# A change to a kernel

A Trainium2 kernel in raw Bass. Each change is traced through the code before it is run; then its result is given, and at the end why.

## The inputs

The reference program's inputs, by name, type and shape:

~~~text
L0_attn_a_X: float32 [8, 256, 128]
L0_attn_a_Wq: float32 [128, 256]
L0_attn_a_Wk: float32 [128, 256]
L0_attn_a_Wv: float32 [128, 256]
L0_attn_a_Wo: float32 [256, 128]
L0_attn_a_lambda_q1: float32 [16, 8]
L0_attn_a_lambda_k1: float32 [16, 8]
L0_attn_a_lambda_q2: float32 [16, 8]
L0_attn_a_lambda_k2: float32 [16, 8]
L0_attn_a_rms_scale: float32 [16]
L0_attn_b_Wq: float32 [128, 128]
L0_attn_b_Wk: float32 [128, 128]
L0_attn_b_Wv: float32 [128, 128]
L0_attn_b_Wo: float32 [128, 128]
L0_ffn_fc1_A: float32 [32, 128, 64]
L0_ffn_fc1_B: float32 [32, 64, 512]
L0_ffn_fc2_A: float32 [32, 512, 64]
L0_ffn_fc2_B: float32 [32, 64, 128]
L0_ffn_fc1_logits: float32 [32]
L0_ffn_fc2_logits: float32 [32]
~~~

## The kernel

This version passes the check below. Parts that the changes do not touch are left out, as marked.

~~~python
from contextlib import ExitStack
import numpy as np
import concourse.bass as bass
from concourse import mybir
F32 = mybir.dt.float32
BF16 = mybir.dt.bfloat16
I32 = mybir.dt.int32
ALU = mybir.AluOpType
ACT = mybir.ActivationFunctionType
AX = mybir.AxisListType.X
P = 128
SEQS, SEQ, D = 8, 256, 128
TILES = SEQS * SEQ // P
FIRST = 1
TPS = SEQ // P
HEADS, DH = 16, 8
DV = 2 * DH
ROOT_OF_INV_DV = 0.25
MAPS = 2 * HEADS
F = 512
FCH = F // P
PRIMS, R = 32, 64
KR = PRIMS * R // P
LN_EPS = 1e-5
RMS_EPS = 1e-5
LIN_EPS = 1e-12
LAMBDA_INIT = 0.8
SCALE = float(1.0 / np.sqrt(DH))
NEG = -1e30
LOWEST = -3e38
TERMS = 6
Q_COMP, K_COMP = (1, 0, 2), (4, 5, 3)
COMPS, K0_AGAIN = 6, 6
WINDOWS = ((0, 5), (0, 4), (1, 3))
SHIFT_ROWS = 2
TILE_ROWS = 64
SROWS = TERMS * DH
XROWS = SROWS + SHIFT_ROWS
GMAPS = 16
HMAPS = GMAPS // 2
GROUPS = SEQS * MAPS // GMAPS
UMAPS = 4
UNITS = SEQS * MAPS // UMAPS
UPG = GMAPS // UMAPS
UPS = MAPS // UMAPS
SLOTS = 16
BANKS_U = 3
PROBS = 4
L_SHIFT, L_EXP, L_PV, L_OT, L_VAUG = 4, 6, 8, 9, 5
L_DEN, L_DIFF, L_SQ, L_MS, L_ROOT, L_NORM, L_OPT, L_OPROJ, L_STAT = 16, 17, 19, 19, 20, 21, 22, 23, 23
def live(index, count):
    return not isinstance(index, int) or 0 <= index < count
def past(value):
    return not isinstance(value, int) or value > 0
def hybrid_kernel(nc, X, Wq, Wk, Wv, Wo, lq1, lk1, lq2, lk2, rms_scale, bWq, bWk, bWv, bWo,
                  fc1_A, fc1_B, fc2_A, fc2_B, fc1_logits, fc2_logits, out):
    x_tiles = X.rearrange("b (t p) d -> p (b t) d", p=P)
    out_tiles = out.rearrange("b (t p) d -> p (b t) d", p=P)
    parts_dram = nc.dram_tensor("qk_parts", (SEQS, 2, COMPS + 1, P, SEQ), BF16, kind="Internal").ap()
    with ExitStack() as ctx:
        def sb(name, shape, dt=F32):
            return ctx.enter_context(nc.sbuf_tensor(name, shape, dt))
        def sem(name):
            return ctx.enter_context(nc.semaphore(name))
        ps = ctx.enter_context(nc.psum_tensor("ps", [P, 8, 512], F32))
# ... lines 66 to 95 left out
        lg_sum = sb("lg_sum", [P, 2])
        lg_inv = sb("lg_inv", [P, 2])
        mix = sb("mix", [P, 2, PRIMS])
        mix_col = sb("mix_col", [P, 2, KR])
        w1 = sb("w1", [P, F])
        w2 = sb("w2", [P, FCH, D])
        values = sb("values", [P, TILES, HEADS, DV + 1])
        xn1 = sb("xn1", [P, 2, TPS, D])
        xnT1 = sb("xnT1", [P, 2, SEQ])
        qk_parts = sb("qk_parts_sb", [P, 2, 2, COMPS, SEQ], BF16)
        qk_rest = sb("qk_rest", [P, 2, 2, 512])
        a1T = sb("a1T", [P, KR, P])
        a2T = sb("a2T", [P, 4, F])
        stacks = sb("stacks", [P, 4, 2, HMAPS, SEQ], BF16)
        arena = sb("arena", [P, 20992])
        def carve(at, shape, dt=F32, parts=P):
            n = int(np.prod(shape))
            words = n if dt == F32 else n // 2
            ap = arena[0:parts, at:at + words]
            if dt != F32:
                ap = ap.bitcast(dt)
            names = "abcdef"[:len(shape)]
            if len(shape) > 1:
                ap = ap.rearrange(f"p ({' '.join(names)}) -> p {' '.join(names)}",
                                  **{k: s for k, s in zip(names[1:], shape[1:])})
            return ap, at + words
# ... lines 122 to 126 left out
        rowmax, at = carve(at, (2, TPS, GMAPS))
        shift, at = carve(at, (2, SHIFT_ROWS, SEQ), BF16, GMAPS)
        probs, at = carve(at, (PROBS, BANKS_U, 512))
        ot_sb, at = carve(at, (2, SEQ))
        o_sb, at = carve(at, (2, TPS, MAPS, DV + 1))
        rden, at = carve(at, (TPS, MAPS))
# ... lines 133 to 138 left out
        oT, at = carve(at, (TPS, 2, P))
        def part_of(u, side, part):
            return qk_parts[:, u, :, (Q_COMP, K_COMP)[side][part], :]
        def halves(ap):
            return ap.rearrange("p (h t) -> p h t", h=2)
        def stack_rows(slot, side, half, n):
            return stacks[TILE_ROWS * half:TILE_ROWS * half + n, slot, side]
        junk_columns = iter(range(16))
        def load_log_exp(act):
            nc.scalar.preload_act_table_set("natural_log_exp_and_others")
        def load_table(act, function):
            column = next(junk_columns)
            nc.scalar.activation(junk[:, column:column + 1], eps[:], function)
        def fill_ones(slot, filled):
            pair = float(np.array([0x3F803F80], np.uint32).view(np.float32)[0])
            k = stacks[:, slot, 1].rearrange("p m t -> p (m t)").bitcast(F32)
            nc.gpsimd.memset(k, pair).then_inc(filled, 1)
        x_in = [sem(f"x_in{i}") for i in range(4)]
        w_in = sem("w_in")
# ... lines 158 to 171 left out
        xT_done = sem("xT_done")
        xnT_done = sem("xnT_done")
        proj_done = sem("proj_done")
        wqk_done = sem("wqk_done")
        high_done = sem("high_done")
        rest_done = sem("rest_done")
        mid_done = sem("mid_done")
        low_done = sem("low_done")
        v_done = sem("v_done")
        parts_out = [sem(f"parts_out{i}") for i in range(2)]
        stack_in = [sem(f"stack_in{i}") for i in range(4)]
        s_lg = sem("s_lg")
        s_lge = sem("s_lge")
        s_mix = sem("s_mix")
        lam_mul = sem("lam_mul")
        s_lam = sem("s_lam")
        s_lame = sem("s_lame")
        wbT_ps = sem("wbT_ps")
        wbT_done = sem("wbT_done")
# ... lines 191 to 193 left out
        fT_done_act = sem("fT_done_act")
        acc_done = sem("acc_done")
        w12_done = sem("w12_done")
        def load_stack(eng, g, slot):
            half = slot % 2
            seq = g // 2
            row = GMAPS * SEQ
            whole = parts_dram[seq, half]
            for w, (q_at, k_at) in enumerate(WINDOWS):
                for h in range(2):
                    src = bass.AP(whole.tensor, whole.offset + q_at * P * SEQ + h * HMAPS * SEQ,
                                  [[row, 2 * DH], [(k_at - q_at) * P * SEQ, 2], [1, HMAPS * SEQ]])
                    first = TILE_ROWS * h + 2 * DH * w
                    eng.dma_start(stacks[first:first + 2 * DH, slot].rearrange("p s m t -> p s (m t)"), src)\
                       .then_inc(stack_in[slot], 16)
        def carry_wait(eng, tick):
            eng.sem_inc(tick, 1)
# ... lines 211 to 218 left out
            carry_wait(dve, tick)
            for t in range(n):
                last = nc.vector.bn_aggr(moments_new[:, at + t, :], stats[:, at + t, :])
            last.then_inc(aggr_sem, 1)
            dve.wait_ge(aggr_sem, first + 2 * k + 1)
            nc.vector.tensor_scalar(moments[:, bass.ds(tile, n), :], moments_new[:, at:at + n, :], 1.0, None,
                                    op0=ALU.mult).then_inc(aggr_sem, 1)
        FGROUPS = 4 + KR
        X_BANK, PROJ_BANKS, ACC_BANK, FT_BANK = 0, (1, 2, 3, 7), 4, 5
        FACTORS = (((0, 1), ()), ((2,), (0,)), ((3,), (1,)), ((), (2,)), ((4, 5), (3,)), ((6, 7, 8), (4, 5, 6)),
                   ((9, 10, 11), (7, 8, 9)), ((12, 13), (10, 11)),
                   ((14, 15), (12, 13)), ((16,), (14,)), ((17,), (15,)), ((18,), (16,)), ((19,), (17,)), ((), (18, 19)))
        HEAD_SLOTS = len(FACTORS) - SEQS
        def proj_bank(b, i):
            return ps[:, PROJ_BANKS[(3 * b + i) % 4], :]
        def scaled_by_scalar(i):
            return i >= 5 and i % 2 == 1 or i >= 14
        def scaled_wait(eng, i):
            if scaled_by_scalar(i):
                eng.wait_ge(fT_done_act, sum(scaled_by_scalar(n) for n in range(i + 1)))
            else:
                eng.wait_ge(fT_done, sum(not scaled_by_scalar(n) for n in range(i + 1)))
        def scale_factors_scalar(act, slot):
            for i in FACTORS[slot][0]:
                if scaled_by_scalar(i):
                    act.wait_ge(fT_ps, i + 1)
                    if i >= 8:
                        act.wait_ge(acc_done, i - 3)
                    nc.scalar.activation(a2T[:, (i - 4) % 4, :], ps[:, FT_BANK + i % 2, :], ACT.Copy,
                                         scale=mix_col[:, 1, i - 4:i - 3]).then_inc(fT_done_act, 1)
        def scale_factors_vector(dve, slot):
            for i in FACTORS[slot][0]:
                if i < 4:
                    dve.wait_ge(fT_ps, i + 1)
                    nc.vector.tensor_tensor(
                        a1T[:, 4 * i:4 * i + 4, :],
                        ps[:, FT_BANK + i % 2, :].rearrange("p (c d) -> p c d", c=4),
                        mix_col[:, 0, 4 * i:4 * i + 4].unsqueeze(2).to_broadcast([P, 4, P]),
                        op=ALU.mult).then_inc(fT_done, 1)
                elif not scaled_by_scalar(i):
                    dve.wait_ge(fT_ps, i + 1)
                    if i >= 8:
                        dve.wait_ge(acc_done, i - 3)
                    nc.vector.tensor_scalar(a2T[:, (i - 4) % 4, :], ps[:, FT_BANK + i % 2, :],
                                            mix_col[:, 1, i - 4:i - 3], None,
                                            op0=ALU.mult).then_inc(fT_done, 1)
        def factors_tensor(pe, slot):
            def factor_transposes(i):
                if i == 0:
                    pe.wait_ge(fc1_a_in, 16)
                if i >= 4 and i % 4 == 0:
                    pe.wait_ge(fc2_a_in[i // 4 - 1], 16 * FCH)
# ... lines 271 to 280 left out
            def factor_products(i):
# ... lines 282 to 287 left out
                for j in range(4):
                    if i < 4:
                        c = 4 * i + j
                        last = nc.tensor.matmul(ps[:, ACC_BANK, :], a1T[:, c, :], b1[:, c, :],
                                                start=(c == 0), stop=(c == KR - 1))
                    else:
                        c = i - 4
                        last = nc.tensor.matmul(ps[:, ACC_BANK, j * P:(j + 1) * P], a2T[:, c % 4, j * P:(j + 1) * P],
                                                b2[:, c, :], start=(c == 0 and j == 0),
                                                stop=(c == KR - 1), skip_group_check=True)
                last.then_inc(acc_done, 1)
            ahead, behind = FACTORS[slot]
            for n in range(max(len(ahead), len(behind))):
# ... lines 301 to 304 left out
        def project_sync(sp):
# ... lines 306 to 313 left out
            def load_fc1_b(quarter):
                c = KR // 4 * quarter
                sp.dma_start(b1[:, c:c + KR // 4], fc1_B.rearrange("k r f -> (k r) f")
                             .rearrange("(c p) f -> p c f", p=P)[:, c:c + KR // 4])\
                  .then_inc(fc1_b_in[quarter], 16)
            def load_fc2_a(quarter):
                c = slice(PRIMS // 4 * quarter, PRIMS // 4 * (quarter + 1))
                for j in range(FCH):
                    sp.dma_start(a2[:, j, c], fc2_A[c, j * P:(j + 1) * P].rearrange("k p r -> p k r"))\
                      .then_inc(fc2_a_in[quarter], 16)
# ... lines 324 to 329 left out
                sp.dma_start(lam_in[:, i, :],
                             w.rearrange("h d -> (h d)").partition_broadcast(P)).then_inc(small_in, 16)
            for i in range(P // DV):
                sp.dma_start(rms_col[DV * i:DV * (i + 1), :],
                             rms_scale.rearrange("(p a) -> p a", a=1)).then_inc(rms_in, 16)
            for b in range(SEQS):
                sp.wait_ge(low_done, 2 * b + 2)
                for half in range(2):
                    sp.dma_start(parts_dram[b, half, 0:COMPS].rearrange("c p t -> p c t"),
                                 qk_parts[:, b % 2, half]).then_inc(parts_out[b % 2], 16)
                sp.dma_start(parts_dram[b, :, K0_AGAIN].rearrange("h p t -> p h t"),
                             part_of(b % 2, 1, 0)).then_inc(parts_out[b % 2], 16)
                if b < 2:
                    load_fc1_b(2 + b)
                if b == 2:
                    sp.dma_start(b2, fc2_B.rearrange("k r f -> (k r) f").rearrange("(c p) f -> p c f", p=P))\
                      .then_inc(fc2_b_in, 16)
                if b == 6:
                    sp.wait_ge(parts_out[0], 48)
                    sp.wait_ge(stacks_filled, 4)
                    load_stack(sp, 0, 0)
                if 3 <= b < 7:
                    load_fc2_a(b - 3)
                if b == 6:
                    load_stack(sp, 1, 1)
            for u in range(2):
                sp.wait_ge(parts_out[u], 48 * SEQS // 2)
        def project_gpsimd(pool):
            nc.gpsimd.memset(eps[:], LN_EPS).then_inc(eps_done, 1)
            nc.gpsimd.memset(ident[:], 0.0).then_inc(consts, 1)
            pool.wait_ge(consts, 1)
            nc.gpsimd.affine_select(out=ident[:], in_=ident[:], compare_op=ALU.not_equal, fill=1.0,
                                    base=0, pattern=[[-1, P]], channel_multiplier=1).then_inc(consts, 1)
            nc.gpsimd.memset(upto[:], 1.0)
            nc.gpsimd.memset(ones[:], 1.0)
            nc.gpsimd.memset(future[:], 0.0)
            nc.gpsimd.memset(future_bf[:], 0.0).then_inc(consts, 1)
            pool.wait_ge(consts, 3)
            nc.gpsimd.affine_select(out=upto[:], in_=upto[:], compare_op=ALU.is_ge, fill=0.0,
                                    base=0, pattern=[[1, P]], channel_multiplier=-1).then_inc(consts, 1)
            nc.gpsimd.affine_select(out=future_bf[:], in_=future_bf[:], compare_op=ALU.is_ge, fill=NEG,
                                    base=0, pattern=[[0, 2], [-1, P]], channel_multiplier=1)
            nc.gpsimd.affine_select(out=future[:], in_=future[:], compare_op=ALU.is_ge, fill=NEG,
                                    base=0, pattern=[[-1, P]], channel_multiplier=1).then_inc(consts, 1)
            nc.gpsimd.tensor_copy(ident_bf[:], ident[:]).then_inc(consts, 1)
            nc.gpsimd.memset(values[:, :, :, DV], 1.0)
            for slot in range(4):
                fill_ones(slot, stacks_filled)
            for b in range(SEQS):
                for side in range(2):
                    pool.wait_ge(mid_done, 2 * b + side + 1)
                    nc.gpsimd.tensor_tensor(part_of(b % 2, side, 2), halves(qk_rest[:, b % 2, side, :]),
                                            part_of(b % 2, side, 1), op=ALU.subtract).then_inc(low_done, 1)
        def project_scalar(act):
            act.wait_ge(eps_done, 1)
            load_log_exp(act)
            for i in range(4):
                if i == 1:
                    act.wait_ge(w_in, 16 * 3)
                    for side in range(2):
                        nc.scalar.copy(wqk[:, side].rearrange("k c (d m) -> k c d m", d=DH),
                                       wqkv[:, side].rearrange("k (c m d) -> k c d m", c=2, d=DH))\
                            .then_inc(wqk_done, 1)
                c = slice(4 * i, 4 * i + 4)
                act.wait_ge(moments_done, 4 * i + 4)
                nc.scalar.activation(log_var[:, c], moments[:, c, 1], ACT.Ln, bias=eps[:, 0:1]).then_inc(log_done, 1)
                act.wait_ge(log_done, i + 1)
                nc.scalar.activation(rstd[:, c], log_var[:, c], ACT.Exp, scale=-0.5).then_inc(rstd_done, 1)
            def columns(b):
                act.wait_ge(xT_done, b + 1)
                nc.scalar.copy(xnT1[:, b % 2, :], ps[:, X_BANK, 0:SEQ]).then_inc(xnT_done, 1)
            columns(0)
            for b in range(SEQS):
                if b + 1 < SEQS:
                    columns(b + 1)
                if b >= 2:
                    act.wait_ge(parts_out[b % 2], 48 * (b // 2))
                for side in range(2):
                    act.wait_ge(proj_done, 3 * b + side + 1)
                    nc.scalar.copy(part_of(b % 2, side, 0), halves(proj_bank(b, side))).then_inc(high_done, 1)
                act.wait_ge(proj_done, 3 * b + 3)
                for t in range(TPS):
                    last = nc.scalar.copy(values[:, TPS * b + t, :, 0:DV],
                                          proj_bank(b, 2)[:, t * 256:(t + 1) * 256]
                                          .rearrange("p (h d) -> p h d", h=HEADS))
                last.then_inc(v_done, 1)
                if b == 0:
                    for i in range(2):
                        act.wait_ge(s_lg, 2)
                        nc.scalar.activation(lg_exp[:, i, :], logits[:, i, :], ACT.Exp,
                                             bias=lg_negmax[:, i:i + 1],
                                             accum_out=lg_sum[:, i:i + 1]).then_inc(s_lge, 1)
                if b == 2:
                    act.wait_ge(s_lam, 2)
                    nc.scalar.activation(lam_exp[:], lam_sum[:], ACT.Exp).then_inc(s_lame, 1)
                if b == 4:
                    act.wait_ge(s_mix, 5)
                scale_factors_scalar(act, b)
            act.wait_ge(wbT_ps, 1)
            nc.scalar.copy(wbT[:].rearrange("p a b -> p (a b)"), ps[:, X_BANK, :]).then_inc(wbT_done, 1)
        def project_vector(dve):
            def first_moments(i):
                dve.wait_ge(x_in[i], 16)
                for t in range(4 * i, 4 * i + 4):
                    nc.vector.bn_stats(stats[:, t, :], xs[:, t, :]).then_inc(stats_done, 1)
                dve.wait_ge(stats_done, 4 * i + 4)
                for t in range(4 * i, 4 * i + 4):
                    nc.vector.bn_aggr(moments[:, t, :], stats[:, t, :]).then_inc(moments_done, 1)
            def rows(b):
                dve.wait_ge(rstd_done, b // 2 + 1)
                if b >= 2:
                    dve.wait_ge(xT_done, b - 1)
                for t in range(TPS):
                    tile = TPS * b + t
                    last = nc.vector.tensor_scalar(xn1[:, b % 2, t, :], xs[:, tile, :],
                                                   moments[:, tile, 0:1], rstd[:, tile:tile + 1],
                                                   op0=ALU.subtract, op1=ALU.mult)
                last.then_inc(xn_done, 1)
            def split(b):
                for side in range(2):
                    dve.wait_ge(high_done, 2 * b + side + 1)
                    if b >= 2:
                        dve.wait_ge(low_done, 2 * (b - 1))
                    nc.vector.tensor_tensor(
                        halves(qk_rest[:, b % 2, side, :]), halves(proj_bank(b, side)),
                        part_of(b % 2, side, 0), op=ALU.subtract).then_inc(rest_done, 1)
                for side in range(2):
                    dve.wait_ge(rest_done, 2 * b + side + 1)
                    nc.vector.tensor_copy(part_of(b % 2, side, 1), halves(qk_rest[:, b % 2, side, :]))\
                        .then_inc(mid_done, 1)
            first_moments(0)
            rows(0)
            first_moments(1)
            rows(1)
            first_moments(2)
            first_moments(3)
            dve.wait_ge(logits_in, 16 * 2)
            for i in range(2):
                nc.vector.tensor_reduce(out=lg_negmax[:, i:i + 1], in_=logits[:, i, :], axis=AX, op=ALU.max,
                                        negate=True).then_inc(s_lg, 1)
            def mixing_weights():
                dve.wait_ge(s_lge, 2)
                nc.vector.reciprocal(lg_inv[:], lg_sum[:]).then_inc(s_mix, 1)
                dve.wait_ge(s_mix, 1)
                for i in range(2):
                    nc.vector.tensor_scalar(mix[:, i, :], lg_exp[:, i, :], lg_inv[:, i:i + 1], None,
                                            op0=ALU.mult).then_inc(s_mix, 1)
                dve.wait_ge(s_mix, 3)
                for k in range(2):
                    half = slice(64 * k, 64 * k + 64)
                    nc.vector.tensor_copy(mix_col[half], mix[half].rearrange("p i (c k) -> p i c k", k=2)[:, :, :, k])\
                        .then_inc(s_mix, 1)
            def lambdas():
                dve.wait_ge(small_in, 16 * 9)
                for i in range(2):
                    nc.vector.tensor_tensor(lam_prod[:, i, :], lam_in[:, 2 * i, :], lam_in[:, 2 * i + 1, :],
                                            op=ALU.mult).then_inc(lam_mul, 1)
                for i in range(2):
                    dve.wait_ge(lam_mul, i + 1)
                    nc.vector.tensor_reduce(out=lam_sum[:, i, :],
                                            in_=lam_prod[:, i, :].rearrange("p (h d) -> p h d", d=DH),
                                            axis=AX, op=ALU.add).then_inc(s_lam, 1)
            def output_weights():
                dve.wait_ge(s_lame, 1)
                nc.vector.scalar_tensor_tensor(out=lam[:], in0=lam_exp[:, 0, :], scalar=LAMBDA_INIT,
                                               in1=lam_exp[:, 1, :], op0=ALU.add, op1=ALU.subtract)\
                    .then_inc(s_lam, 1)
                dve.wait_ge(rms_in, 16 * P // DV)
                nc.vector.tensor_scalar(wo[:], wo_raw[:], rms_col[:, 0:1], 1.0 - LAMBDA_INIT,
                                        op0=ALU.mult, op1=ALU.mult).then_inc(wo_done, 1)
            for b in range(SEQS):
# ... lines 501 to 511 left out
                if b == 4:
                    dve.wait_ge(acc_done, 4)
                    nc.vector.tensor_copy(w1[:], ps[:, ACC_BANK, :]).then_inc(w12_done, 1)
        def project_tensor(pe):
            pe.wait_ge(consts, 2)
            pe.wait_ge(wqk_done, 2)
            def transposes(b):
                pe.wait_ge(xn_done, b + 1)
                for t in range(TPS):
                    last = nc.tensor.transpose(ps[:, X_BANK, t * P:(t + 1) * P], xn1[:, b % 2, t, :], ident[:])
                last.then_inc(xT_done, 1)
            def bank_free(b, i):
                n = 3 * b + i - 4
                if n >= 0:
                    if n % 3 == 2:
                        pe.wait_ge(v_done, n // 3 + 1)
                    else:
                        pe.wait_ge(rest_done, 2 * (n // 3) + n % 3 + 1)
            transposes(0)
            for b in range(SEQS):
# ... lines 532 to 552 left out
            pe.wait_ge(wbT_done, 1)
            pe.wait_ge(rest_done, 2 * SEQS)
            pe.wait_ge(v_done, SEQS)
        vaug_done = sem("vaug_done")
# ... lines 557 to 583 left out
        S_BANK, T_BANK, O_BANK, M_BANK = 0, 3, 5, 7
        TAIL = UPS + 1
        TAIL_OUT = L_OPT - UPS
        def turns(eng, emit, amid, head):
            for it in range(UNITS // SLOTS):
                for j in range(SLOTS):
                    emit(it, j)
                    if it == 0 and j <= HEAD_SLOTS:
                        head(j)
            for j in range(L_STAT - UPS + 1):
                amid(j)
                emit(UNITS // SLOTS, j)
        def unit(it, j, lag):
            return SLOTS * it + j - lag
        def group(it, j, lag):
            return (SLOTS // UPG) * it + (j - lag) // UPG
        def seq(it, j, lag):
            return (SLOTS // UPS) * it + (j - lag) // UPS
        def shifts_before(it, j):
            return (SLOTS // UPG) * it + (j - L_SHIFT - 1) // UPG + 1
        def attend_sync(sp):
            load_stack(sp, 2, 2)
            def store_shift(g, slot):
                sp.wait_ge(shift_lo, g + 1)
                for h in range(2):
                    for part in range(SHIFT_ROWS):
                        row = TILE_ROWS * h + SROWS + part
                        sp.dma_start(stacks[row:row + 1, slot, 0],
                                     shift[HMAPS * h:HMAPS * (h + 1), slot % 2, part, :])\
                          .then_inc(shift_in[slot][h], 16)
            store_shift(0, 0)
            load_stack(sp, 3, 3)
            for it in range(GROUPS // 4 - 1):
                for k in range(4):
                    g = 4 * it + k
                    store_shift(g + 1, (k + 1) % 4)
                    sp.wait_ge(scoredT, BANKS_U * UPG * (g + 1))
                    load_stack(sp, g + 4, k)
            for g in range(GROUPS - 4, GROUPS - 1):
                store_shift(g + 1, (g + 1) % 4)
        def attend_gpsimd(pool, amid):
            def normalise(it, j):
                b = seq(it, j, L_NORM)
                if (j - L_NORM) % UPS == 0 and live(b, SEQS):
                    pool.wait_ge(root, FIRST + b + 1)
                    nc.gpsimd.tensor_tensor(
                        o_n.rearrange("p t h d -> p (t h) d"), o1.rearrange("p t h d -> p (t h) d"),
                        mrms.unsqueeze(2).to_broadcast([P, TPS * HEADS, DV]),
                        op=ALU.mult).then_inc(normed, 1)
            for started in (post, normed):
                pool.sem_inc(started, FIRST)
            def emit(it, j):
                n = unit(it, j, L_EXP)
                if live(n, UNITS):
                    r = (j - L_EXP) % PROBS
                    for s in range(BANKS_U):
# ... lines 640 to 643 left out
                        else:
                            diag = probs[:, r, s, :].rearrange("p (m q) -> p m q", m=UMAPS)
                        nc.gpsimd.affine_select(out=diag, in_=diag, compare_op=ALU.is_ge, fill=0.0, base=0,
                                                pattern=[[0, 2 if s < 2 else UMAPS], [1, P]],
                                                channel_multiplier=-1).then_inc(masked, 1)
# ... lines 649 to 668 left out
                if (j - L_DIFF) % UPS == 0 and live(b, SEQS):
# ... lines 670 to 676 left out
                    pool.wait_ge(post, FIRST + 4 * b + 3)
                    nc.gpsimd.tensor_tensor(o1, o1, o2, op=ALU.subtract).then_inc(post, 1)
            turns(pool, emit, amid, lambda slot: None)
        def attend_scalar(act, amid):
            def emit(it, j):
# ... lines 682 to 703 left out
                if live(n, UNITS):
                    r = (j - L_PV) % 2
                    act.wait_ge(pv_done, n + 1)
                    if past(n - 1):
                        act.wait_ge(ott_done, n - 1)
                    nc.scalar.copy(ot_sb[:, r, :], ps[:, O_BANK + r, 0:SEQ]).then_inc(ot_copied, 1)
                n = unit(it, j, L_OT)
                if live(n, UNITS):
# ... lines 712 to 727 left out
            def squares(it, j):
                b = seq(it, j, L_SQ)
                if (j - L_SQ) % UPS == 0 and live(b, SEQS):
                    act.wait_ge(post, FIRST + 4 * b + 4)
                    if past(b):
                        act.wait_ge(nT_done, FIRST + b)
                    nc.scalar.activation(o_n.rearrange("p t h d -> p (t h d)"),
                                         o1.rearrange("p t h d -> p (t h d)"), ACT.Square,
                                         scale=ROOT_OF_INV_DV).then_inc(sq_done, 1)
            def inverse_root(it, j):
                b = seq(it, j, L_ROOT)
                if (j - L_ROOT) % UPS == 0 and live(b, SEQS):
                    act.wait_ge(ms_raw, FIRST + b + 1)
                    nc.scalar.activation(msum, msum, ACT.Ln, bias=eps[:, 0:1]).then_inc(ms_log, 1)
                    act.wait_ge(ms_log, b + 1)
                    if past(b):
                        act.wait_ge(normed, FIRST + b)
                    nc.scalar.activation(mrms, msum, ACT.Exp, scale=-0.5).then_inc(root, 1)
            def columns(it, j):
                b = seq(it, j, L_OPT)
                if (j - L_OPT) % UPS == 0 and live(b, SEQS):
                    act.wait_ge(nT_done, FIRST + b + 1)
                    nc.scalar.copy(oT.rearrange("p a b c -> p (a b c)"), ps[:, M_BANK, :])\
                        .then_inc(oT_done, 1)
            def shift_high(it, j):
                g, k = group(it, j, L_SHIFT), (j - L_SHIFT) // UPG
                act.wait_ge(maxT_done, g + 1)
                if past(g - 1):
                    for h in range(2):
                        act.wait_ge(shift_in[(k - 2) % 4][h], 32 * (it + (k - 2) // 4 + 1))
                nc.scalar.activation(shift[:, k % 2, 0, :], ps[0:GMAPS, M_BANK, 0:SEQ], ACT.Copy,
                                     scale=-1.0).then_inc(shift_hi, 1)
            def head(slot):
                if slot < HEAD_SLOTS:
                    scale_factors_scalar(act, SEQS + slot)
                if slot == HEAD_SLOTS - 1:
                    act.wait_ge(acc_done, FGROUPS)
                    nc.scalar.copy(w2[:].rearrange("p a b -> p (a b)"), ps[:, ACC_BANK, :]).then_inc(w12_done, 1)
            turns(act, emit, amid, head)
        def attend_vector(dve, amid):
            for started in (ms_raw, resid_done, mom2_done, root):
                dve.sem_inc(started, FIRST)
            def shift_low(it, j):
                g = group(it, j, L_SHIFT)
                if (j - L_SHIFT) % UPG == 0 and live(g, GROUPS):
                    k = (j - L_SHIFT) // UPG
                    dve.wait_ge(shift_hi, g + 1)
                    nc.vector.scalar_tensor_tensor(
                        out=shift[:, k % 2, 1, :], in0=ps[0:GMAPS, M_BANK, 0:SEQ], scalar=-1.0,
                        in1=shift[:, k % 2, 0, :], op0=ALU.mult, op1=ALU.subtract).then_inc(shift_lo, 1)
            def residual(it, j):
                b = seq(it, j, L_OPROJ)
                if (j - L_OPROJ) % UPS == 0 and live(b, SEQS):
                    dve.wait_ge(oproj_done, b + 1)
                    x2 = xs[:, bass.ds(2 * b, 2), :].rearrange("p t d -> p (t d)")
                    nc.vector.tensor_tensor(x2, ps[:, M_BANK, 0:TPS * D], x2, op=ALU.add)\
                        .then_inc(resid_done, 1)
            def mean_squares(it, j):
                b = seq(it, j, L_MS)
                if (j - L_MS) % UPS == 0 and live(b, SEQS):
                    dve.wait_ge(sq_done, b + 1)
                    if past(b):
                        dve.wait_ge(root, FIRST + b)
                    nc.vector.tensor_reduce(out=msum, in_=o_n.rearrange("p t h d -> p (t h) d"), axis=AX,
                                            op=ALU.add).then_inc(ms_raw, 1)
            def emit(it, j):
                n = unit(it, j, 0)
                if live(n, UNITS):
# ... lines 796 to 808 left out
                    nc.vector.tensor_reduce(
                        out=rowmax[:, gs, 1, UMAPS * uu:UMAPS * (uu + 1)],
                        in_=ps[:, S_BANK + 1:S_BANK + 3, :].rearrange("p b (m k) -> p (b m) k", m=2),
                        axis=AX, op=ALU.max).then_inc(maxed, 2)
                    mean_squares(it, j)
                else:
# ... lines 815 to 828 left out
            def head(slot):
                if slot < HEAD_SLOTS:
                    scale_factors_vector(dve, SEQS + slot)
                if slot == HEAD_SLOTS:
                    scaled_wait(dve, FGROUPS - 1)
                    nc.vector.memset(ps[:, O_BANK:O_BANK + 2, 0:SEQ], 0.0).then_inc(cleared, 1)
            turns(dve, emit, amid, head)
        def attend_tensor(pe, amid):
            pe.sem_inc(nT_done, FIRST)
            def scores_wait(it, j, s):
                n = unit(it, j, 0)
                slot = j // UPG % 4
                if live(n, UNITS):
                    if s == 0 and j % UPG == 0:
                        pe.wait_ge(stack_in[slot], 16 * 2 * len(WINDOWS) * (it + 1))
                    if past(n):
                        pe.wait_ge(maxed, BANKS_U * (n - 1) + s + 1)
# ... lines 846 to 860 left out
            def score_masks(it, j):
                if live(unit(it, j, 0), UNITS):
                    for s in range(1, BANKS_U):
                        bank = ps[:, S_BANK + s, :]
                        nc.tensor.matmul(bank.rearrange("p (m k) -> p m k", m=2)[:, :, P:SEQ], ident_bf[:],
                                         future_bf[:], start=False, stop=True,
                                         skip_group_check=True).then_inc(scored, 1)
            def shifted_wait(it, j, s):
                n = unit(it, j, L_EXP)
                jj = j - L_EXP
                if live(n, UNITS):
                    if s == 0 and jj % 2 == 0:
                        pe.wait_ge(shift_in[jj // UPG % 4][jj % UPG // 2], 32 * (it + jj // SLOTS + 1))
                    if past(BANKS_U * n + s - 1):
                        pe.wait_ge(exp_done, BANKS_U * n + s - 1)
                    if n == 0 and s == 1:
                        pe.wait_ge(w12_done, 2)
# ... lines 878 to 981 left out
            def transposes_copied(it, j):
                n = unit(it, j, L_OT)
                n = min(n, UNITS) if isinstance(n, int) else n
                if past(n):
                    pe.wait_ge(o_copied, n)
            def output_projection(it, j):
                b = seq(it, j, L_OPROJ)
                if (j - L_OPROJ) % UPS == 0 and live(b, SEQS):
                    pe.wait_ge(oT_done, b + 1)
                    transposes_copied(it, j)
                    for t in range(TPS):
                        for c in range(2):
                            last = nc.tensor.matmul(ps[:, M_BANK, t * D:(t + 1) * D], oT[:, t, c, :],
                                                    wo[:, c, :], start=(c == 0), stop=(c == 1))
                    last.then_inc(oproj_done, 1)
            def head(slot):
                if slot < HEAD_SLOTS:
                    factors_tensor(pe, SEQS + slot)
            turns(pe, emit, amid, head)
        BT = 4
        BLOCKS = TILES // BT
        SPB = BT // TPS
# ... lines 1004 to 1008 left out
        def feed_sems(tag):
            return {k: sem(f"{tag}_{k}") for k in "log rstd ln xn xT xnT up gelu down res st mom stored".split()}
        F1, F2 = feed_sems("f1"), feed_sems("f2")
        def block_log(act, S, *blocks):
            for k in blocks:
                c = slice(BT * k, BT * k + BT)
                nc.scalar.activation(log_var[:, c], moments[:, c, 1], ACT.Ln, bias=eps[:, 0:1]).then_inc(S["log"], 1)
        def block_rstd(act, S, *blocks):
            for k in blocks:
                c = slice(BT * k, BT * k + BT)
                act.wait_ge(S["log"], k + 1)
                nc.scalar.activation(rstd[:, c], log_var[:, c], ACT.Exp, scale=-0.5).then_inc(S["rstd"], 1)
        def block_shift(dve, S, *blocks):
            for k in blocks:
                c = slice(BT * k, BT * k + BT)
                dve.wait_ge(S["rstd"], k + 1)
                nc.vector.scalar_tensor_tensor(out=shift_ln[:, c], in0=moments[:, c, 0], scalar=-1.0,
                                               in1=rstd[:, c], op0=ALU.mult, op1=ALU.mult).then_inc(S["ln"], 1)
        def normed_rows(act, out_tile, tile):
            return nc.scalar.activation(out_tile, xs[:, tile, :], ACT.Identity, bias=shift_ln[:, bass.ds(tile, 1)],
                                        scale=rstd[:, bass.ds(tile, 1)])
        def feed_rows_scalar(act, S, k):
            act.wait_ge(S["ln"], k + 1)
            if k >= 2:
                act.wait_ge(S["xT"], k - 1)
            for t in range(BT):
                last = normed_rows(act, f_xn[:, k % 2, t, :], BT * k + t)
            last.then_inc(S["xn"], 1)
        def feed_columns_scalar(act, S, k):
            act.wait_ge(S["xT"], k + 1)
            if k >= 2:
                act.wait_ge(S["up"], FCH * (k - 1))
            nc.scalar.copy(f_xnT[:, k % 2, :], ps[:, k % 2, :]).then_inc(S["xnT"], 1)
        def feed_gelu_scalar(act, S, k):
            if k >= 2:
                act.wait_ge(S["down"], k - 1)
            for c in range(FCH):
                act.wait_ge(S["up"], FCH * k + c + 1)
                nc.scalar.activation(hT[:, k % 2, c, :], ps[:, 2 + c, :], ACT.Gelu_apprx_tanh)\
                    .then_inc(S["gelu"], 1)
        def feed_residual_vector(dve, S, k):
            x4 = xs[:, BT * k:BT * k + BT, :].rearrange("p t d -> p (t d)")
            dve.wait_ge(S["down"], k + 1)
            nc.vector.tensor_tensor(x4, ps[:, 6 + k % 2, :], x4, op=ALU.add).then_inc(S["res"], 1)
            if S is F1:
                dve.wait_ge(S["res"], k + 1)
                token_moments(dve, tick_dve, BT * k, BT, S["st"], S["mom"], k, at=TPS)
        def feed_transpose_tensor(pe, S, k):
            pe.wait_ge(S["xn"], k + 1)
            if k >= 2:
                pe.wait_ge(S["xnT"], k - 1)
            for t in range(BT):
                last = nc.tensor.transpose(ps[:, k % 2, t * P:(t + 1) * P], f_xn[:, k % 2, t, :], ident[:])
            last.then_inc(S["xT"], 1)
        def feed_up_tensor(pe, S, k):
            pe.wait_ge(S["xnT"], k + 1)
            for c in range(FCH):
                if k > 0:
                    pe.wait_ge(S["gelu"], FCH * (k - 1) + c + 1)
                nc.tensor.matmul(ps[:, 2 + c, :], w1[:, c * P:(c + 1) * P], f_xnT[:, k % 2, :],
                                 start=True, stop=True).then_inc(S["up"], 1)
        def feed_down_tensor(pe, S, k):
            pe.wait_ge(S["gelu"], FCH * (k + 1))
            if k >= 2:
                pe.wait_ge(S["res"], k - 1)
            for t in range(BT):
                for c in range(FCH):
                    last = nc.tensor.matmul(ps[:, 6 + k % 2, t * D:(t + 1) * D],
                                            hT[:, k % 2, c, t * P:(t + 1) * P], w2[:, c, :],
                                            start=(c == 0), stop=(c == FCH - 1))
            last.then_inc(S["down"], 1)
        def feed_store_sync(sp):
            for k in range(TILES // BT):
                sp.wait_ge(F2["res"], k + 1)
                sp.dma_start(out_tiles[:, BT * k:BT * k + BT, :], xs[:, BT * k:BT * k + BT, :])\
                  .then_inc(F2["stored"], 16)
            sp.wait_ge(F2["stored"], 16 * TILES // BT)
        E1 = DH + 1
        EG = 3
# ... lines 1088 to 1100 left out
        L = {k: sem(f"l_{k}") for k in names}
        PROJ, SUM, BACK = 1, 2, 3
        def slots(eng, emit, amid):
            for m in range(4):
                amid(m)
                emit(m // 2, m % 2)
            amid(4)
            for it in range(2, SEQS // 2):
                for u in range(2):
                    emit(it, u)
            for m in range(BACK):
                amid(SEQS + m)
                emit(SEQS // 2 + m // 2, m % 2)
# ... lines 1114 to 1147 left out
        def linear_scalar(act, amid):
            def emit(it, u):
# ... lines 1150 to 1158 left out
                if live(b, SEQS):
                    for t in range(TPS):
# ... lines 1161 to 1165 left out
                        if past(b - 1):
                            act.wait_ge(L["kv"], 2 * TPS * (b - 1))
                        nc.scalar.copy(vb[:, w, t, :], ps[:, 1 + t, 2 * D:3 * D]).then_inc(L["v"], 1)
                        act.wait_ge(L["neg"], TPS * b + t + 1)
                        nc.scalar.activation(low[:, w, t, :], low[:, w, t, :], ACT.Exp, scale=-1.0)\
                            .then_inc(L["exp"], 1)
                b = 2 * it + u
                if live(b, SEQS):
                    act.wait_ge(L["xT"], b + 1)
                    if past(b - 1):
                        act.wait_ge(L["qkv"], TPS * (b - 1))
                    nc.scalar.copy(xnT[:, u, :], ps[:, 0, 0:TPS * P]).then_inc(L["xnT"], 1)
                b, w = 2 * it + u - BACK, (u - BACK) % 2
                if live(b, SEQS):
                    act.wait_ge(L["oT"], FIRST + b + 1)
                    if past(b - 1):
                        act.wait_ge(L["out"], FIRST + b - 1)
                    nc.scalar.copy(oT_l[:, w, :], ps[:, 7, 0:TPS * P]).then_inc(L["oTs"], 1)
            slots(act, emit, amid)
        def linear_vector(dve, amid):
            def weigh(it, u, i):
                b, w = 2 * it + u - SUM, (u - SUM) % 2
                if live(b, SEQS):
                    t, e = i // EG, i % EG
                    dve.wait_ge(L["pre"], 2 * EG * b + i + 1)
                    if past(TPS * b + t - 1):
                        dve.wait_ge(L["nd"], TPS * b + t - 1)
                    nc.vector.tensor_tensor(
                        prod[:, t, EG * e:EG * e + EG, :],
                        ps[:, 3 + (2 * EG * w + i) % 4, 0:EG * D].rearrange("p (e d) -> p e d", e=EG),
                        phi[:, w, t, 0:D].unsqueeze(1).to_broadcast([P, EG, D]),
                        op=ALU.mult).then_inc(L["prod"], 1)
            def sum_width(it, u, t):
                b, w = 2 * it + u - SUM, (u - SUM) % 2
                if live(b, SEQS):
                    dve.wait_ge(L["prod"], 2 * EG * b + EG * (t + 1))
                    if past(b - 1):
                        dve.wait_ge(L["oraw"], FIRST + b - 1)
                    nc.vector.tensor_reduce(
                        out=nd[:, w, t].rearrange("p e h -> p (e h)"),
                        in_=prod[:, t].rearrange("p e (h d) -> p (e h) d", d=DH), axis=AX,
                        op=ALU.add).then_inc(L["nd"], 1)
            def elu(it, u, t):
                b, w = 2 * it + u - PROJ, (u - PROJ) % 2
                if live(b, SEQS):
                    dve.wait_ge(L["exp"], TPS * b + t + 1)
                    if past(b - 1):
                        dve.wait_ge(L["kv"], 2 * TPS * (b - 1))
                        dve.wait_ge(L["prod"], 2 * EG * (b - 1))
                    nc.vector.scalar_tensor_tensor(
                        out=phi[:, w, t, :], in0=ps[:, 1 + t, 0:2 * D], scalar=0.0,
                        in1=low[:, w, t, :], op0=ALU.max, op1=ALU.add).then_inc(L["phi"], 1)
            def emit(it, u):
                weigh(it, u, 0)
# ... lines 1220 to 1299 left out
            def _(sp):
                project_sync(sp)
                attend_sync(sp)
                feed_store_sync(sp)
            @block.gpsimd
            def _(pool):
                project_gpsimd(pool)
                attend_gpsimd(pool, lambda slot: None)
                linear_gpsimd(pool, lambda slot: None)
# ... lines 1309 to 1387 left out
                def amid_attend(slot):
                    if slot == TAIL - 2:
                        dve.wait_ge(scoredT, BANKS_U * UNITS)
                        block_shift(dve, F1, 0, 1, 2)
                    if slot == TAIL_OUT + 1:
                        feed_residual_vector(dve, F1, 0)
# ... lines 1394 to 1469 left out
_INS = ['L0_attn_a_X', 'L0_attn_a_Wq', 'L0_attn_a_Wk', 'L0_attn_a_Wv', 'L0_attn_a_Wo',
# ... lines 1471 to 1474 left out
_OUTS = [((SEQS, SEQ, D), 'float32')]
def kernel(**inputs):
# ... lines 1477 to 1482 left out
    for name in _INS:
        a = _np.ascontiguousarray(inputs[name])
        arrays[f"in_{name}_dram"] = a
        args.append(nc.dram_tensor(f"in_{name}_dram", a.shape, _mybir.dt.from_np(a.dtype), kind="ExternalInput").ap())
    for i, (shape, dtype) in enumerate(_OUTS):
        dt = _mybir.dt.from_np(_np.dtype(dtype))
        args.append(nc.dram_tensor(f"out_{i}_dram", shape, dt, kind="ExternalOutput").ap())
# ... lines 1490 to 1493 left out
~~~

## The check

Each version is built for the chip and then run in the instruction-level simulator with its race detector on. The run must end, and the outputs must be finite and agree with the reference within bounds. A version can fail by a data race, a semaphore race, a deadlock, NaN or inf, wrong values, a read of memory that it has not written, or a refusal by the build. The simulator fills memory that was never written with NaN and refuses most reads of bytes that still belong to an earlier tile.

## Change 1, to the kernel above

~~~diff
--- before.py
+++ after.py
@@ -46,6 +46,7 @@
 SLOTS = 16
 BANKS_U = 3
 PROBS = 4
+PARTS = 3
 L_SHIFT, L_EXP, L_PV, L_OT, L_VAUG = 4, 6, 8, 9, 5
 L_DEN, L_DIFF, L_SQ, L_MS, L_ROOT, L_NORM, L_OPT, L_OPROJ, L_STAT = 16, 17, 19, 19, 20, 21, 22, 23, 23
 def live(index, count):
@@ -102,10 +103,10 @@
         values = sb("values", [P, TILES, HEADS, DV + 1])
         xn1 = sb("xn1", [P, 2, TPS, D])
         xnT1 = sb("xnT1", [P, 2, SEQ])
-        qk_parts = sb("qk_parts_sb", [P, 2, 2, COMPS, SEQ], BF16)
+        qk_parts = sb("qk_parts_sb", [P, PARTS, 2, COMPS, SEQ], BF16)
         qk_rest = sb("qk_rest", [P, 2, 2, 512])
         a1T = sb("a1T", [P, KR, P])
-        a2T = sb("a2T", [P, 4, F])
+        a2T = a1T[:].rearrange("p (c j) d -> p c (j d)", c=4)
         stacks = sb("stacks", [P, 4, 2, HMAPS, SEQ], BF16)
         arena = sb("arena", [P, 20992])
         def carve(at, shape, dt=F32, parts=P):
@@ -178,7 +179,7 @@
         mid_done = sem("mid_done")
         low_done = sem("low_done")
         v_done = sem("v_done")
-        parts_out = [sem(f"parts_out{i}") for i in range(2)]
+        parts_out = [sem(f"parts_out{i}") for i in range(PARTS)]
         stack_in = [sem(f"stack_in{i}") for i in range(4)]
         s_lg = sem("s_lg")
         s_lge = sem("s_lge")
@@ -225,9 +226,10 @@
                                     op0=ALU.mult).then_inc(aggr_sem, 1)
         FGROUPS = 4 + KR
         X_BANK, PROJ_BANKS, ACC_BANK, FT_BANK = 0, (1, 2, 3, 7), 4, 5
-        FACTORS = (((0, 1), ()), ((2,), (0,)), ((3,), (1,)), ((), (2,)), ((4, 5), (3,)), ((6, 7, 8), (4, 5, 6)),
-                   ((9, 10, 11), (7, 8, 9)), ((12, 13), (10, 11)),
-                   ((14, 15), (12, 13)), ((16,), (14,)), ((17,), (15,)), ((18,), (16,)), ((19,), (17,)), ((), (18, 19)))
+        FACTORS = (((0, 1), ()), ((2,), (0,)), ((3,), (1,)), ((), (2,)), ((), (3,)), ((4, 5), ()),
+                   ((6, 7, 8), (4, 5, 6)), ((9, 10, 11), (7, 8, 9)),
+                   ((12, 13), (10, 11)), ((14, 15), (12, 13)), ((16,), (14, 15)), ((17, 18), (16,)),
+                   ((19,), (17, 18)), ((), (19,)))
         HEAD_SLOTS = len(FACTORS) - SEQS
         def proj_bank(b, i):
             return ps[:, PROJ_BANKS[(3 * b + i) % 4], :]
@@ -242,8 +244,7 @@
             for i in FACTORS[slot][0]:
                 if scaled_by_scalar(i):
                     act.wait_ge(fT_ps, i + 1)
-                    if i >= 8:
-                        act.wait_ge(acc_done, i - 3)
+                    act.wait_ge(acc_done, max(4, i - 3))
                     nc.scalar.activation(a2T[:, (i - 4) % 4, :], ps[:, FT_BANK + i % 2, :], ACT.Copy,
                                          scale=mix_col[:, 1, i - 4:i - 3]).then_inc(fT_done_act, 1)
         def scale_factors_vector(dve, slot):
@@ -257,8 +258,7 @@
                         op=ALU.mult).then_inc(fT_done, 1)
                 elif not scaled_by_scalar(i):
                     dve.wait_ge(fT_ps, i + 1)
-                    if i >= 8:
-                        dve.wait_ge(acc_done, i - 3)
+                    dve.wait_ge(acc_done, max(4, i - 3))
                     nc.vector.tensor_scalar(a2T[:, (i - 4) % 4, :], ps[:, FT_BANK + i % 2, :],
                                             mix_col[:, 1, i - 4:i - 3], None,
                                             op0=ALU.mult).then_inc(fT_done, 1)
@@ -336,24 +336,24 @@
                 sp.wait_ge(low_done, 2 * b + 2)
                 for half in range(2):
                     sp.dma_start(parts_dram[b, half, 0:COMPS].rearrange("c p t -> p c t"),
-                                 qk_parts[:, b % 2, half]).then_inc(parts_out[b % 2], 16)
+                                 qk_parts[:, b % PARTS, half]).then_inc(parts_out[b % PARTS], 16)
                 sp.dma_start(parts_dram[b, :, K0_AGAIN].rearrange("h p t -> p h t"),
-                             part_of(b % 2, 1, 0)).then_inc(parts_out[b % 2], 16)
+                             part_of(b % PARTS, 1, 0)).then_inc(parts_out[b % PARTS], 16)
                 if b < 2:
                     load_fc1_b(2 + b)
                 if b == 2:
                     sp.dma_start(b2, fc2_B.rearrange("k r f -> (k r) f").rearrange("(c p) f -> p c f", p=P))\
                       .then_inc(fc2_b_in, 16)
-                if b == 6:
+                if 3 <= b < 5:
+                    load_fc2_a(b - 3)
+                if b == 5:
                     sp.wait_ge(parts_out[0], 48)
                     sp.wait_ge(stacks_filled, 4)
                     load_stack(sp, 0, 0)
-                if 3 <= b < 7:
-                    load_fc2_a(b - 3)
                 if b == 6:
                     load_stack(sp, 1, 1)
-            for u in range(2):
-                sp.wait_ge(parts_out[u], 48 * SEQS // 2)
+            load_fc2_a(2)
+            load_fc2_a(3)
         def project_gpsimd(pool):
             nc.gpsimd.memset(eps[:], LN_EPS).then_inc(eps_done, 1)
             nc.gpsimd.memset(ident[:], 0.0).then_inc(consts, 1)
@@ -378,8 +378,8 @@
             for b in range(SEQS):
                 for side in range(2):
                     pool.wait_ge(mid_done, 2 * b + side + 1)
-                    nc.gpsimd.tensor_tensor(part_of(b % 2, side, 2), halves(qk_rest[:, b % 2, side, :]),
-                                            part_of(b % 2, side, 1), op=ALU.subtract).then_inc(low_done, 1)
+                    nc.gpsimd.tensor_tensor(part_of(b % PARTS, side, 2), halves(qk_rest[:, b % 2, side, :]),
+                                            part_of(b % PARTS, side, 1), op=ALU.subtract).then_inc(low_done, 1)
         def project_scalar(act):
             act.wait_ge(eps_done, 1)
             load_log_exp(act)
@@ -402,11 +402,11 @@
             for b in range(SEQS):
                 if b + 1 < SEQS:
                     columns(b + 1)
-                if b >= 2:
-                    act.wait_ge(parts_out[b % 2], 48 * (b // 2))
+                if b >= PARTS:
+                    act.wait_ge(parts_out[b % PARTS], 48 * (b // PARTS))
                 for side in range(2):
                     act.wait_ge(proj_done, 3 * b + side + 1)
-                    nc.scalar.copy(part_of(b % 2, side, 0), halves(proj_bank(b, side))).then_inc(high_done, 1)
+                    nc.scalar.copy(part_of(b % PARTS, side, 0), halves(proj_bank(b, side))).then_inc(high_done, 1)
                 act.wait_ge(proj_done, 3 * b + 3)
                 for t in range(TPS):
                     last = nc.scalar.copy(values[:, TPS * b + t, :, 0:DV],
@@ -452,10 +452,10 @@
                         dve.wait_ge(low_done, 2 * (b - 1))
                     nc.vector.tensor_tensor(
                         halves(qk_rest[:, b % 2, side, :]), halves(proj_bank(b, side)),
-                        part_of(b % 2, side, 0), op=ALU.subtract).then_inc(rest_done, 1)
+                        part_of(b % PARTS, side, 0), op=ALU.subtract).then_inc(rest_done, 1)
                 for side in range(2):
                     dve.wait_ge(rest_done, 2 * b + side + 1)
-                    nc.vector.tensor_copy(part_of(b % 2, side, 1), halves(qk_rest[:, b % 2, side, :]))\
+                    nc.vector.tensor_copy(part_of(b % PARTS, side, 1), halves(qk_rest[:, b % 2, side, :]))\
                         .then_inc(mid_done, 1)
             first_moments(0)
             rows(0)
@@ -602,6 +602,7 @@
         def shifts_before(it, j):
             return (SLOTS // UPG) * it + (j - L_SHIFT - 1) // UPG + 1
         def attend_sync(sp):
+            sp.wait_ge(parts_out[1], 48)
             load_stack(sp, 2, 2)
             def store_shift(g, slot):
                 sp.wait_ge(shift_lo, g + 1)
@@ -611,8 +612,10 @@
                         sp.dma_start(stacks[row:row + 1, slot, 0],
                                      shift[HMAPS * h:HMAPS * (h + 1), slot % 2, part, :])\
                           .then_inc(shift_in[slot][h], 16)
+            load_stack(sp, 3, 3)
             store_shift(0, 0)
-            load_stack(sp, 3, 3)
+            for b in range(SEQS - PARTS, SEQS):
+                sp.wait_ge(parts_out[b % PARTS], 48 * (b // PARTS + 1))
             for it in range(GROUPS // 4 - 1):
                 for k in range(4):
                     g = 4 * it + k
~~~

### Trace

1. Hunks in order.
 - `PARTS = 3` is a new constant.
 - `qk_parts` gets a third buffer. `a2T` becomes a view of `a1T`.
 - `parts_out` becomes three semaphores.
 - `FACTORS` moves factors 4 to 18 or their products to later slots.
 - The `acc_done` waits before writes of `a2T` become `max(4, i - 3)`, on both scaling engines.
 - `project_sync` indexes by `b % PARTS`, loads stack 0 at b=5 instead of 6, issues fc2_A quarters 2 and 3 after the loop, and drops the final `parts_out` waits.
 - Pool, scalar and vector index `part_of` by `b % PARTS`. The scalar waits `48 * (b // PARTS)`.
 - `attend_sync` gains `parts_out` waits and loads stack 3 before `store_shift(0, 0)`.

2. Shapes and space. `a1T` is [128, 16, 128], 2048 words per partition. The view `"p (c j) d -> p c (j d)", c=4` gives [128, 4, 512], also 2048 words, and slot s covers chunks 4s to 4s+3. The merge of j and d is contiguous, so `a2T[:, c % 4, j * P:(j + 1) * P]` is a plain partition-first operand. `qk_parts` grows by 2·6·256·2 = 6144 bytes and 8192 bytes of the old `a2T` go away, so space shrinks.

3. Can an `a2T` write destroy an `a1T` chunk still to be read? Factors 4 to 7 write slots 0 to 3, over chunks 0 to 15. The readers are `factor_products(0..3)`, each ending in `last.then_inc(acc_done, 1)`. For i=4,5,6,7 the wait is max(4, 1..4) = 4, so all four products have completed. The Trainium skill's TensorE page has matmuls complete in program order, so the last matmul's increment covers its group. For i=8 the wait is 5: group 4, the reader of slot 0, is done. For i=19 it is 16: group 15, which read slot 3, is done. The vector's and the scalar's branch both carry the wait, whichever one owns the factor.

4. ACC_BANK turnover. Product 3 now runs in slot 4, and the vector's b=4 block still waits `acc_done, 4` and copies `w1`. Product 4, the first with `start` into the second accumulation, moves from slot 5 to slot 6. Its guard is in the left-out lines of `factor_products`; the move only makes it later than the copy.

5. Does the new `FACTORS` list still cover everything? It has 14 entries, so `HEAD_SLOTS` stays 6. Ahead: 0,1 | 2 | 3 | – | – | 4,5 | 6,7,8 | 9,10,11 | 12,13 | 14,15 | 16 | 17,18 | 19 | –. Behind: – | 0 | 1 | 2 | 3 | – | 4,5,6 | 7,8,9 | 10,11 | 12,13 | 14,15 | 16 | 17,18 | 19. Each of 0 to 19 appears once on each side in ascending order, so the counts in `scaled_wait` keep their meaning. Unequal lengths occurred before as well, as in `((4, 5), (3,))` and `((), (18, 19))`. The loop body itself is left out.

6. Can the new `acc_done` waits close a cycle with the transposes? Taking a transpose of i to need FT_BANK freed by the scaling of i−2:
 - Slot 5: scaling 4 and 5 needs acc 4, produced in PE slot 4, earlier in every queue.
 - Slot 6: transpose 6 needs scaled 4; scaling 6 and 7 needs acc 4; scaling 8 needs acc 5, product 4, which uses scaled 4 only. Products 5 and 6 need scaled 5 and 6.
 - Slot 7: scaling 9, 10, 11 needs acc 6, 7, 8; product 7 (acc 8) needs scaled 7, from slot 6.
 - Slot 8: scaling 12 and 13 needs acc 9 and 10, from slot 7.
 - Slot 9: 14 and 15 need acc 11 and 12, products of slot 8.
 - Slot 10: 16 needs acc 13, product 12 in slot 9.
 - Slot 11: 17 and 18 need acc 14 and 15, products 13 and 14; transpose 18 needs scaled 16 of slot 10.
 - Slot 12: 19 needs acc 16, product 15 in slot 10.
 Every requirement is from an earlier slot, or earlier work within the slot.

7. Interleaving with attention. `turns` emits j and then calls head(j). At j=4 the scalar's shift work waits for PE's emit(0,4), after PE head(3), slot 11. That slot needs scaled 15 and 16, issued by the scalar in heads 1 and 2. PE head(4) needs scaled 17 and 18 from the scalar's head(3). PE head(5) needs 19 from head(4). The scalar's head(5) then waits `acc_done, FGROUPS` and copies `w2`, and PE's L_EXP work waits `w12_done, 2`. The vector's `memset` of the O banks still follows `scaled_wait(dve, FGROUPS - 1)` in head(6). No cycle results.

8. fc2_A timing. Transposes 4, 8, 12, 16 wait quarters 0 to 3. Quarter 0 is issued at sp b=3 (low_done 8) and is needed in slot 5; quarter 1 at b=4 (low_done 10), needed in slot 6. Quarters 2 and 3 follow low_done 16 and are needed in slots 8 and 10, in attention's head. The last projection does not depend on slot 8, so nothing waits on itself. Where `a2` lives is left out; its last reader, transpose 19, stays in slot 12, so its live range does not extend.

9. `qk_parts` reuse. Each b adds 3·16 = 48 to `parts_out[b % 3]`. Scalar trips: b=3 waits [0] ≥ 48 (b=0), b=4 [1] ≥ 48, b=5 [2] ≥ 48, b=6 [0] ≥ 96 (b=0,3), b=7 [1] ≥ 96 (b=1,4). The vector's part 1 write follows `high_done`, and the pool's part 2 write follows `mid_done`, so both inherit the wait. `qk_rest` keeps two buffers, and the vector still waits `low_done, 2 * (b - 1)`, the pool's reads of b−2. Could 48 on [0] be met partly by b=3's DMAs? They are issued after b=3's low parts, which follow the scalar's wait for 48; so the first 48 are all b=0's. The skill's warning about two in-flight DMAs sharing a semaphore concerns successive reuses, which this chain separates. The three DMAs of one b share it, but only their full total is awaited.

10. DRAM reads after the removed waits. Stack 0 at b=5 reads sequence 0 after [0] ≥ 48; stack 1 at b=6 reads the same sequence. Stacks 2 and 3 read sequence 1 after the new `sp.wait_ge(parts_out[1], 48)`. Stack 4 onward reads sequences 2 to 7. Before that, the loop over b=5,6,7 waits [2] ≥ 96 (2,5), [0] ≥ 144 (0,3,6) and [1] ≥ 144 (1,4,7). All eight writes are covered, and the totals 96, 144, 144 are reachable. `stacks_filled, 4` still precedes the first load, and slots 0 to 3 have no earlier printed attention reader.

11. Swapping stack 3 and `store_shift(0, 0)`: they touch slots 3 and 0, and `shift_lo` does not feed stack 3. Loading first only removes a delay. The new completion waits depend on DMAs already issued, so the queue advances.

12. Weighing. The riskiest new access is the write of `a2T` slots 0 to 3 over `a1T` chunks; `acc_done, max(4, i - 3)` closes it on both engines. Next is the read of `parts_dram` without the old final waits, closed by the new waits of `attend_sync`. What remains is a left-out use of `a2T`, `parts_out` or a two-buffer `qk_parts`, which cannot be judged here. The forecast is a pass.

Verdict before the run: it passes the check (chance of passing: 85 in 100).

### Result

The version passed the check. It also gave the right result on a Trainium2 chip.

## Why change 1 passed

A near version deadlocked:

~~~text
DeadlockException: Deadlock detected!
simulate(): machine quiescent with 25 timeline(s) still parked — deadlock:
  Core 0: DVE waits for PE, PE waits for DVE.
  Core 0: DVE is stuck at I-2770 (EventSemaphore, just before kernel.py:262): fT_ps (Sem153) is 4 and must be >= 5. PE I-4100 (Matmult, kernel.py:279) would add 1, but comes 8 instructions after I-4091, where PE is stuck; 15 more instructions would add to it.
  Core 0: PE is stuck at I-4091 (Matmult, kernel.py:295): fT_done (Sem154) is 4 and must be >= 5. DVE I-2771 (TensorScalarPtr, kernel.py:262) would add 1, but comes 1 instructio
~~~

From that version to this one:

~~~diff
--- before.py
+++ after.py
@@ -227,6 +227,6 @@
         FGROUPS = 4 + KR
         X_BANK, PROJ_BANKS, ACC_BANK, FT_BANK = 0, (1, 2, 3, 7), 4, 5
-        FACTORS = (((0, 1), ()), ((2,), (0,)), ((3,), (1,)), ((), (2,)), ((), (3,)), ((4, 5, 6), (4,)),
-                   ((7, 8, 9), (5, 6, 7)), ((10, 11), (8, 9)),
+        FACTORS = (((0, 1), ()), ((2,), (0,)), ((3,), (1,)), ((), (2,)), ((), (3,)), ((4, 5), ()),
+                   ((6, 7, 8), (4, 5, 6)), ((9, 10, 11), (7, 8, 9)),
                    ((12, 13), (10, 11)), ((14, 15), (12, 13)), ((16,), (14, 15)), ((17, 18), (16,)),
                    ((19,), (17, 18)), ((), (19,)))
~~~

The place that could most easily have broken is the order in `FACTORS`. The product of factor i waits for its scaling, the scaling waits `fT_ps` for its transpose, and PE issues both product and transpose from one in-order queue. This rule comes from the code and the message.

The near version's row `((4, 5, 6), (4,))` put product 4 and transpose 4 at position 0 of one slot. Its message shows PE stuck at a product matmul, with `fT_done` 4 and 5 needed. DVE waits for `fT_ps` 5 before scaling factor 4, and the transpose that would raise it "comes 8 instructions after". Hence, at equal position, PE issues the product first; the loop lines themselves are left out.

The final rows `((4, 5), ())` and `((6, 7, 8), (4, 5, 6))` transpose 4 and 5 a slot before their products. Product 6 shares a slot with transpose 6 but stands two positions later. The kernel before the change has the same row `((6, 7, 8), (4, 5, 6))` and passes.

The new alias is kept right by `acc_done, max(4, i - 3)`: factors 4 to 7 wait for all four products that read `a1T`. The simulator and the chip run both passed.

The trace in hindsight. The forecast was right. Step 6 is the one that bears on the near version's fault: scaling and product requirements, slot by slot.

Step 1 is false in "moves factors 4 to 18 or their products to later slots". Factor 18 stays ahead in slot 11, and its product moves earlier, from slot 13 to slot 12; only the transposes of 4 to 17 and the products of 4 to 14 move later.

Step 6 closes with "earlier work within the slot" although the loop that orders a slot is left out, and it assumes how FT_BANK is freed. The near message shows that this order decides: product before transpose at equal position. Step 4 leaves the `ACC_BANK` guard to left-out lines, and step 8 the place of `a2`. The pass settles those doubts for the simulator; the chip run gave the right result.

To carry over. When a schedule table is shifted on an in-order engine queue, check for each factor that its transpose is issued before its product, position by position within a slot, along with the waits that guard an aliased buffer.
